# A change to a kernel

A Trainium2 kernel in Tile. Each change is traced through the code before it is run; then its result is given, and at the end why.

## The inputs

From the reference program:

~~~python
kernel_name = 'mk_macaron_d1_jaxref_r8_b2c473'
_drawn_inputs = setup_inputs
def setup_inputs(seed: int=0):
    np.random.seed(seed)
    _w = jnp.asarray
    def _L0_attn_setup():
        import jax, jax.numpy as jnp
        import numpy as np
        HIDDEN = 512
        HEAD_DIM = 128
        N_Q_HEADS = 32
        N_KV_HEADS = 8
        SLIDING_WINDOW = 128
        ROPE_THETA = 10000.0
        BATCH, SEQ = (1, 256)
        def _rope(t, pos):
            d = t.shape[-1]
            half = d // 2
            inv_freq = ROPE_THETA ** (-jnp.arange(half, dtype=jnp.float32) / half)
            ang = pos[:, None].astype(jnp.float32) * inv_freq[None, :]
            cos = jnp.cos(ang)[None, :, None, :]
            sin = jnp.sin(ang)[None, :, None, :]
            t1, t2 = (t[..., :half], t[..., half:])
            return jnp.concatenate([t1 * cos - t2 * sin, t1 * sin + t2 * cos], axis=-1)
        key = jax.random.key(seed)
        ks = jax.random.split(key, 5)
        w_scale = HIDDEN ** (-0.5)
        return {'x': jax.random.normal(ks[0], (BATCH, SEQ, HIDDEN), jnp.float32), 'wq': jax.random.normal(ks[1], (HIDDEN, N_Q_HEADS * HEAD_DIM), jnp.float32) * w_scale, 'wk': jax.random.normal(ks[2], (HIDDEN, N_KV_HEADS * HEAD_DIM), jnp.float32) * w_scale, 'wv': jax.random.normal(ks[3], (HIDDEN, N_KV_HEADS * HEAD_DIM), jnp.float32) * w_scale, 'wo': jax.random.normal(ks[4], (N_Q_HEADS * HEAD_DIM, HIDDEN), jnp.float32) * w_scale}
    _L0_attn_in = _L0_attn_setup()
    def _L0_ffn_setup():
        import jax, jax.numpy as jnp
        import numpy as np
        B, S, D, O, E, R = (2, 512, 512, 512, 8, 16)
        TOP_K = 2
        SCALING = 32.0 / 16.0
        key = jax.random.key(seed)
        k = jax.random.split(key, 6)
        x = jax.random.normal(k[0], (B, S, D), dtype=jnp.float32)
        W_base = jax.random.normal(k[1], (O, D), dtype=jnp.float32) * 0.02
        b_base = jax.random.normal(k[2], (O,), dtype=jnp.float32) * 0.02
        W_router = jax.random.normal(k[3], (E, D), dtype=jnp.float32) * 0.01
        lora_A = jax.random.normal(k[4], (E, R, D), dtype=jnp.float32) * (1.0 / np.sqrt(D))
        lora_B = jax.random.normal(k[5], (E, O, R), dtype=jnp.float32) * 0.02
        return {'x': x, 'W_base': W_base, 'b_base': b_base, 'W_router': W_router, 'lora_A': lora_A, 'lora_B': lora_B}
    _L0_ffn_in = _L0_ffn_setup()
    _d = {'L0_attn_x': _L0_attn_in['x'], 'L0_attn_wq': _L0_attn_in['wq'], 'L0_attn_wk': _L0_attn_in['wk'], 'L0_attn_wv': _L0_attn_in['wv'], 'L0_attn_wo': _L0_attn_in['wo'], 'L0_ffn_W_base': _L0_ffn_in['W_base'], 'L0_ffn_b_base': _L0_ffn_in['b_base'], 'L0_ffn_W_router': _L0_ffn_in['W_router'], 'L0_ffn_lora_A': _L0_ffn_in['lora_A'], 'L0_ffn_lora_B': _L0_ffn_in['lora_B']}
    _x0 = _d['L0_attn_x']
    _d['L0_attn_x'] = jax.random.normal(jax.random.fold_in(jax.random.key(seed), 1), (4, 256, 512), dtype=_x0.dtype)
    del _x0
    return _d
def setup_inputs(seed=0):
    import zlib
    import numpy as np
    out = dict(_drawn_inputs(seed))
    spreads = {}
    factors = {}
    for name, (base, spread) in spreads.items():
        noise = np.random.default_rng([zlib.crc32(name.encode()), seed]).standard_normal(out[name].shape)
        drawn = base * np.exp(spread * noise) if base else spread * noise
        out[name] = jnp.asarray(drawn.astype(out[name].dtype))
    for name, factor in factors.items():
        out[name] = (out[name] * factor).astype(out[name].dtype)
    return out
~~~

## The kernel

This version passes the check below.

~~~python
from collections import deque
from contextlib import ExitStack
import numpy as np
import concourse.bass as bass
import concourse.tile as tile
from concourse import mybir
from concourse.bass import ts
from concourse.masks import make_identity
from concourse._compat import with_exitstack
F32 = mybir.dt.float32
AF = mybir.ActivationFunctionType
ALU = mybir.AluOpType
AX = mybir.AxisListType
P = 128
B, S, D = 4, 256, 512
T = B * S
NT = T // P
NH, NKV, HD = 32, 8, 128
G = NH // NKV
E, R = 8, 16
KC = D // P
NHALF = 2
TH = T // NHALF
TPH = NT // NHALF
BPH = B // NHALF
BLK = 32
NB = P // BLK
EPS = 1e-5
SCALING = 32.0 / 16.0
SM_SCALE = HD ** -0.5
NEG = -3.0e38
@with_exitstack
def macaron_kernel(
    ctx: ExitStack,
    tc: tile.TileContext,
    x: bass.AP,
    wq: bass.AP,
    wk: bass.AP,
    wv: bass.AP,
    wo: bass.AP,
    w_base: bass.AP,
    b_base: bass.AP,
    w_ar: bass.AP,
    w_b: bass.AP,
    cos: bass.AP,
    sin: bass.AP,
    out: bass.AP,
):
    nc = tc.nc
    const = ctx.enter_context(tc.tile_pool(name="const", bufs=1))
    sb = ctx.enter_context(tc.tile_pool(name="sb", bufs=2))
    ps = ctx.enter_context(tc.tile_pool(name="ps", bufs=2, space=bass.MemoryType.PSUM))
    def mm_bank(name):
        return ps.tile([P, 512], F32, tag="mm", bufs=4, name=name)
    def score_bank(name):
        return ps.tile([P, 512], F32, tag="s", bufs=4, name=name)
    xt = [const.tile([P, D], F32, tag=f"x{t}", name=f"x{t}") for t in range(NT)]
    def load_x(*ts_):
        for t in ts_:
            nc.sync.dma_start(out=xt[t], in_=x[ts(t, P), :])
    load_x(0, 1)
    ar_sb = const.tile([P, KC, E * R + E], F32, name="ar_sb")
    nc.sync.dma_start(out=ar_sb, in_=w_ar.rearrange("(c p) f -> p c f", p=P))
    load_x(2, 3)
    wb_sb = const.tile([P, KC, D], F32, name="wb_sb")
    nc.sync.dma_start(out=wb_sb, in_=w_base.rearrange("(c p) f -> p c f", p=P))
    half_bias = const.tile([P, D], F32, name="half_bias")
    nc.sync.dma_start(out=half_bias, in_=b_base.partition_broadcast(P))
    load_x(4, 5, 6, 7)
    lb_sb = const.tile([E * R, D], F32, name="lb_sb")
    nc.sync.dma_start(out=lb_sb, in_=w_b)
    cos_sb = const.tile([HD, S], F32, name="cos_sb")
    nc.sync.dma_start(out=cos_sb, in_=cos[:, :S])
    sin_sb = const.tile([HD, S], F32, name="sin_sb")
    nc.sync.dma_start(out=sin_sb, in_=sin[:, :S])
    weights = {}
    def load_k(h, g):
        wk_g = sb.tile([P, KC, 2 * HD], F32, tag="wk", bufs=1, name=f"wk_{h}_{g}")
        nc.sync.dma_start(
            out=wk_g, in_=wk[:, ts(g // 2, 2 * HD)].rearrange("(c p) f -> p c f", p=P)
        )
        weights["k", h, g] = wk_g
    def load_q(h, g):
        wq_g = sb.tile([P, KC, G * HD], F32, tag="wq", bufs=1, name=f"wq_{h}_{g}")
        nc.sync.dma_start(out=wq_g, in_=wq[:, ts(g, G * HD)].rearrange("(c p) f -> p c f", p=P))
        weights["q", h, g] = wq_g
    def load_v(h, g):
        wv_g = sb.tile([P, KC, 2 * HD], F32, tag="wv", bufs=1, name=f"wv_{h}_{g}")
        nc.sync.dma_start(
            out=wv_g, in_=wv[:, ts(g // 2, 2 * HD)].rearrange("(c p) f -> p c f", p=P)
        )
        weights["v", h, g] = wv_g
    def sums_a(a11, a12, a21, a22, s2, s3, s4):
        for dst, p, q, op in (
            (s3, a11, a21, ALU.subtract), (a21, a21, a22, ALU.add),
            (s2, a21, a11, ALU.subtract), (s4, a12, s2, ALU.subtract),
        ):
            nc.gpsimd.tensor_tensor(dst, p, q, op)
        return a11, a12, s4, a22, a21, s2, s3
    def sums_b(b11, b12, b21, b22, t1, t2, t3, t4):
        for dst, p, q in ((t3, b22, b12), (t1, b12, b11), (t2, b22, t1), (t4, b21, t2)):
            nc.gpsimd.tensor_tensor(dst, p, q, ALU.subtract)
        return b11, b21, b22, t4, t1, t2, t3
    def sum_weights(kind, h, g):
        w = weights[kind, h, g]
        n = w.shape[-1] // 2
        new = sb.tile([P, 3, 2, n], F32, tag=f"w{kind}s", bufs=1, name=f"w{kind}s_{h}_{g}")
        weights[kind + "s", h, g] = sums_a(
            w[:, :2, :n], w[:, 2:, :n], w[:, :2, n:], w[:, 2:, n:], *(new[:, i] for i in range(3))
        )
    def load_o(h, g):
        wo_g = sb.tile([P, G, D], F32, tag="wo", name=f"wo_{h}_{g}")
        nc.sync.dma_start(out=wo_g, in_=wo[ts(g, G * HD), :].rearrange("(c p) f -> p c f", p=P))
        weights["o", h, g] = wo_g
    def sum_o_weights(h, g):
        w = weights["o", h, g]
        new = sb.tile([P, 3, 2, D // 2], F32, tag="wos", bufs=1, name=f"wos_{h}_{g}")
        t1 = w[:, :2, D // 2 :]
        if (h, g) == groups[-1]:
            t1 = sb.tile([P, 3, 2, D // 2], F32, tag="wqs", bufs=1, name=f"wot_{h}_{g}")[:, 0]
        weights["os", h, g] = sums_b(
            w[:, :2, : D // 2], w[:, :2, D // 2 :], w[:, 2:, : D // 2], w[:, 2:, D // 2 :],
            t1, *(new[:, i] for i in range(3)),
        )
    eps = const.tile([P, 1], F32, name="eps")
    nc.gpsimd.memset(eps, EPS)
    root = const.tile([P, 1], F32, name="root")
    nc.scalar.activation(root, eps, AF.Sqrt)
    ident = const.tile([P, P], F32, name="ident")
    make_identity(nc, ident)
    idle = ps.tile([P, KC, P], F32, tag="s", bufs=4, name="idle")
    for n in range(16):
        nc.tensor.transpose(idle[:, n % KC, :], ident, ident)
    def by_heads(dst, make):
        make(dst, 0)
        other = sb.tile(list(dst.shape), F32, tag="by_heads", bufs=1, name=f"{dst.name}_hi")
        for j in range(1, G):
            make(other, j * BLK)
            nc.gpsimd.tensor_copy(dst[ts(j, BLK), :], other[ts(j, BLK), :])
    def fill_mask(dst, row):
        nc.gpsimd.memset(dst, 0.0)
        nc.gpsimd.affine_select(
            out=dst, in_=dst, compare_op=ALU.is_ge,
            fill=NEG, base=P - BLK - row, pattern=[[-1, P]], channel_multiplier=1,
        )
    mask = const.tile([P, P], F32, name="mask")
    by_heads(mask, fill_mask)
    def fill_pick(dst, row):
        nc.gpsimd.memset(dst, 1.0)
        nc.gpsimd.affine_select(
            out=dst, in_=dst, compare_op=ALU.is_ge,
            fill=0.0, base=P - BLK - row, pattern=[[-1, P + BLK]], channel_multiplier=1,
        )
    pick = const.tile([P, P + BLK], F32, name="pick")
    by_heads(pick, fill_pick)
    def picked(p):
        n = (2 * p + 2) * BLK
        w = pick[:, P - BLK - 2 * p * BLK :][:, :n].bitcast(mybir.dt.int32).unsqueeze(1)
        return bass.AP(tensor=w.tensor, offset=w.offset, ap=[w.ap[0], [-BLK, 2], w.ap[2]])
    probs = const.tile([P, 2 * NB, P], F32, name="probs")
    for e in range(NB - 1):
        nc.gpsimd.memset(probs[:, e, (e + 1) * BLK :], 0.0)
    old = const.tile([P, NB, BLK], F32, name="old")
    nc.gpsimd.memset(old, 1.0)
    nc.gpsimd.affine_select(
        out=old, in_=old, compare_op=ALU.is_gt,
        fill=0.0, base=0, pattern=[[-BLK, NB], [-1, BLK]], channel_multiplier=1,
    )
    new = const.tile([P, NB, BLK], F32, name="new")
    nc.gpsimd.tensor_scalar(new, old, -1.0, 1.0, ALU.mult, ALU.add)
    rank = const.tile([P, E], F32, name="rank")
    for e in range(E):
        nc.gpsimd.memset(rank[:, e : e + 1], float(E - e))
    nc.gpsimd.tensor_scalar(half_bias, half_bias, 0.5, None, ALU.mult)
    moments = {}
    def measure(t, tag):
        stats = sb.tile([P, nc.vector.BN_STATS_DIM], F32, tag="stats", bufs=4, name=f"st_{tag}_{t}")
        nc.vector.bn_stats(stats, xt[t])
        mv = sb.tile([P, nc.vector.BN_AGGR_DIM], F32, tag="mv", bufs=4, name=f"mv_{tag}_{t}")
        nc.vector.bn_aggr(mv, stats)
        std = sb.tile([P, 1], F32, tag="std", bufs=4, name=f"sd_{tag}_{t}")
        nc.scalar.activation(std, mv[:, 1:2], AF.Sqrt, bias=eps)
        moments[tag, t] = mv, std
    def scale(t, tag):
        if (tag, t) not in moments:
            measure(t, tag)
        mv, std = moments[tag, t]
        rstd = sb.tile([P, 1], F32, tag="rstd", bufs=4, name=f"rs_{tag}_{t}")
        nc.vector.reciprocal(rstd, std)
        xc = sb.tile([P, D], F32, tag="xc", bufs=3, name=f"xc_{tag}_{t}")
        if tag == "f1":
            shift = sb.tile([P, 1], F32, tag="shift", bufs=4, name=f"sh_{tag}_{t}")
            nc.vector.scalar_tensor_tensor(shift, mv[:, 0:1], -1.0, rstd, ALU.mult, ALU.mult)
            nc.scalar.activation(xc, xt[t], AF.Identity, bias=shift, scale=rstd)
        else:
            nc.vector.tensor_scalar(xc, xt[t], mv[:, 0:1], rstd, ALU.subtract, ALU.mult)
        moments[tag, t] = xc
    def norm(t, xn, i, tag, scaled=False):
        if not scaled:
            scale(t, tag)
        xc = moments[tag, t]
        pt = ps.tile([P, KC, P], F32, tag="s", bufs=4, name=f"pt_{tag}_{t}")
        for c in range(KC):
            nc.tensor.transpose(pt[:, c, :], xc[:, ts(c, P)], ident)
        nc.scalar.copy(xn[:, :, ts(i, P)], pt)
    def route(t0, n_tiles, hl, tag):
        def small(n, name):
            return sb.tile([P, n_tiles, n], F32, tag=name, bufs=1, name=f"{name}_{tag}_{t0}")
        def wide(a):
            return a.to_broadcast([P, n_tiles, E])
        logits = hl[:, :, E * R :]
        rk = rank.unsqueeze(1).to_broadcast([P, n_tiles, E])
        m1, m2, r1, r2 = (small(1, n) for n in ("m1", "m2", "r1", "r2"))
        l1, k1, s1, l2, k2, s2, pe = (small(E, n) for n in ("l1", "k1", "s1", "l2", "k2", "s2", "pe"))
        den = small(1, "den")
        v = nc.vector
        v.tensor_reduce(m1, logits, AX.X, ALU.max)
        v.tensor_tensor(l1, logits, wide(m1), ALU.subtract)
        nc.scalar.activation(pe, l1, AF.Exp)
        v.scalar_tensor_tensor(k1, l1, 0.0, rk, ALU.is_equal, ALU.mult)
        v.tensor_reduce(r1, k1, AX.X, ALU.max)
        v.tensor_tensor(s1, k1, wide(r1), ALU.is_equal)
        v.scalar_tensor_tensor(l2, s1, NEG, l1, ALU.mult, ALU.add)
        v.tensor_reduce(m2, l2, AX.X, ALU.max)
        v.tensor_tensor(k2, l2, wide(m2), ALU.is_equal)
        v.tensor_tensor(k2, k2, rk, ALU.mult)
        v.tensor_reduce(r2, k2, AX.X, ALU.max)
        v.tensor_tensor(s2, k2, wide(r2), ALU.is_equal)
        v.tensor_tensor(s1, s1, s2, ALU.add)
        v.tensor_tensor(pe, pe, s1, ALU.mult)
        v.tensor_reduce(den, pe, AX.X, ALU.add)
        v.reciprocal(den, den)
        v.scalar_tensor_tensor(pe, pe, SCALING, wide(den), ALU.mult, ALU.mult)
        for i in range(n_tiles):
            ha = hl[:, i, : E * R].rearrange("p (e r) -> p e r", e=E)
            nc.gpsimd.tensor_tensor(ha, ha, pe[:, i, :].unsqueeze(2).to_broadcast([P, E, R]), ALU.mult)
    def ffn(tiles, tag, then):
        n, t0 = len(tiles), tiles[0]
        xf, po, state = {}, {}, {}
        def x_of(i, c):
            return xf[i // 2][:, c, ts(i % 2, P)]
        def enter(i, scaled=False):
            if i % 2 == 0:
                xf[i // 2] = sb.tile(
                    [P, KC, 2 * P], F32, tag="oT", bufs=4, name=f"xn_{tag}_{tiles[i]}"
                )
            norm(tiles[i], xf[i // 2], i % 2, tag, scaled)
        def look(i):
            measure(tiles[i], tag)
        def shape(i):
            scale(tiles[i], tag)
        def turn(i):
            enter(i, scaled=True)
        def narrow(i):
            t = tiles[i]
            if i == 0:
                state["hl"] = sb.tile([P, TPH, E * R + E], F32, tag="hl", name=f"hl_{tag}_{t0}")[:, :n, :]
            pa = score_bank(f"pa_{tag}_{t}")
            for c in range(KC):
                nc.tensor.matmul(
                    pa[:, : E * R + E], x_of(i, c), ar_sb[:, c, :],
                    start=(c == 0), stop=(c == KC - 1),
                )
            nc.scalar.copy(state["hl"][:, i, :], pa[:, : E * R + E])
            nc.gpsimd.tensor_tensor(xt[t], xt[t], half_bias, ALU.add)
        def shares():
            route(t0, n, state["hl"], tag)
        def base(i, chunks=range(KC)):
            if chunks[0] == 0:
                po[i] = mm_bank(f"po_{tag}_{tiles[i]}")
            for c in chunks:
                nc.tensor.matmul(po[i], x_of(i, c), wb_sb[:, c, :], start=(c == 0), stop=False)
        def gated():
            hl = state["hl"]
            pt = ps.tile([P, n, P], F32, tag="s", bufs=4, name=f"ph_{tag}_{t0}")
            for i in range(n):
                nc.tensor.transpose(pt[:, i, :], hl[:, i, : E * R], ident)
            state["ht"] = sb.tile([P, TPH, P], F32, tag="ht", bufs=1, name=f"ht_{tag}_{t0}")
            nc.scalar.copy(state["ht"][:, :n, :], pt)
        def leave(i):
            out, t = po.pop(i), tiles[i]
            nc.tensor.matmul(out, state["ht"][:, i, :], lb_sb, start=False, stop=True)
            nc.vector.scalar_tensor_tensor(xt[t], out, 0.5, xt[t], ALU.mult, ALU.add)
            then(t)
        steps = {
            "M": look, "X": shape, "T": turn, "N": enter, "A": narrow, "R": shares, "G": gated,
            "B": base, "H": lambda i: base(i, range(KC // 2)), "K": lambda i: base(i, range(KC // 2, KC)),
            "L": leave,
        }
        return lambda s: steps[s[0]](*(int(i) for i in s[1:]))
    qT, kT, vS, xs, z, total = {}, {}, {}, {}, {}, {}
    def rope(dst, src, name, view=lambda t: t, later=None):
        a = sb.tile([HD, TH], F32, tag="ra", name=f"ra_{name}")
        b = sb.tile([HD, TH], F32, tag="rb", name=f"rb_{name}")
        half, n = HD // 2, TH // S
        def twice(t):
            return t.rearrange("p (n s) -> p n s", n=n)
        def angle(t):
            return t.unsqueeze(1).to_broadcast([t.shape[0], n, S])
        nc.vector.tensor_tensor(twice(a), twice(src), angle(cos_sb), ALU.mult)
        for o, i in ((0, half), (half, 0)):
            nc.vector.tensor_tensor(
                twice(b[o : o + half, :]), twice(src[i : i + half, :]),
                angle(sin_sb[o : o + half, :]), ALU.mult,
            )
        def close():
            nc.gpsimd.tensor_tensor(dst, view(a), view(b), ALU.add)
        close() if later is None else later.append(close)
    def sum_tokens(h, *engines):
        sums = sb.tile([P, 4, 2, S], F32, tag="xs", bufs=1, name=f"xs_{h}")
        (b11, b12), (b21, b22) = ((xa[h][:, c : c + 2, :S], xa[h][:, c : c + 2, S:]) for c in (0, 2))
        t1, t2, t3, t4 = (sums[:, i] for i in range(4))
        xs[h] = (b11, b21, b22, t4, t1, t2, t3)
        return {
            n: lambda engine=engine, ops=ops: engine.tensor_tensor(*ops, ALU.subtract)
            for n, engine, ops in zip(
                range(1, 5), engines,
                ((t1, b12, b11), (t2, b22, t1), (t3, b22, b12), (t4, b21, t2)),
            )
        }
    def add(dst, bank, other):
        nc.vector.tensor_tensor(dst, bank, other, ALU.add)
    def temp(name, at):
        return sb.tile([HD, TH], F32, tag=name, bufs=1, name=f"{name}_{at}")
    def queries(h, g, copy, later=None):
        state = {}
        qT[h, g] = sb.tile([HD, BPH, S // BLK, G, BLK], F32, tag="qT", name=f"qT_{h}_{g}")
        def product(n, bank=None):
            w, x = weights["qs", h, g][n - 1], xs[h][n - 1]
            new = bank is None
            if new:
                bank = mm_bank(f"q{n}_{h}_{g}")
            for j in range(2):
                for c in range(2):
                    nc.tensor.matmul(
                        bank[:, ts(j, S)], w[:, c, ts(j, HD)], x[:, c, :],
                        start=(new and j == 0 and c == 0), stop=(c == 1), skip_group_check=True,
                    )
            return bank
        def turn(b, j, src, later=None):
            rope(
                qT[h, g][:, b, :, j : j + 2, :], src, f"q_{h}_{g}_{b}_{j}",
                lambda t: t.rearrange("p (j e q) -> p e j q", j=2, q=BLK), later,
            )
        def first():
            state["p1"] = product(1)
            state["p1c"] = temp("p1c", f"q_{h}_{g}")
            copy(state["p1c"], state["p1"])
        def sixth():
            state["p6"], state["u2"] = product(6), temp("u2", f"q_{h}_{g}")
            add(state["u2"], state["p6"], state["p1c"])
        def seventh():
            state["p7"], state["v1"] = product(7), temp("v1", f"q_{h}_{g}")
            add(state["v1"], state["p7"], state["u2"])
        def fifth():
            state["p5"] = product(5)
            add(state["p6"], state["p5"], state["v1"])
            turn(1, 2, state["p6"])
        def second():
            turn(0, 0, product(2, state["p1"]))
        def fourth():
            bank = product(4, state["p7"])
            add(bank, bank, state["u2"])
            turn(0, 2, bank)
        def third():
            product(3, state["p5"])
            add(state["p5"], state["p5"], state["u2"])
            turn(1, 0, state["p5"], later)
        return {"1": first, "2": second, "3": third, "4": fourth, "5": fifth, "6": sixth, "7": seventh}
    def keys(h, g):
        x, w = xs[h], weights["ks", h, g]
        banks = [mm_bank(f"k{n}_{h}_{g}").rearrange("p (b s) -> p b s", b=BPH) for n in range(2)]
        (c11, c12), (c21, c22) = ((bank[:, 0, :], bank[:, 1, :]) for bank in banks)
        p1c, u2, v1 = (temp(n, f"k_{h}_{g}")[:, :S] for n in ("p1c", "u2", "v1"))
        def product(n, dst, start=False):
            for c in range(2):
                nc.tensor.matmul(
                    dst, w[n - 1][:, c, :], x[n - 1][:, c, :],
                    start=(start and c == 0), stop=(c == 1), skip_group_check=True,
                )
        for i in range(2):
            kT[h, g + i] = sb.tile([HD, TH], F32, tag="kT", bufs=3, name=f"kT_{h}_{g + i}")
        def first():
            product(1, c11, True)
            nc.scalar.copy(p1c, c11)
            product(6, c22, True)
        def both():
            add(u2, c22, p1c)
        def second():
            product(5, c12)
            add(v1, c12, u2)
            product(7, c21)
            add(c22, c21, v1)
        def others():
            product(2, c11)
            product(4, c21)
            add(c21, c21, u2)
            rope(kT[h, g + 1], banks[1].rearrange("p b s -> p (b s)"), f"k_{h}_{g + 1}")
            product(3, c12)
            add(c12, c12, u2)
            rope(kT[h, g], banks[0].rearrange("p b s -> p (b s)"), f"k_{h}_{g}")
        return first, both, second, others
    def project_values(h, g):
        x, w = xs[h], weights["vs", h, g]
        dst = sb.tile([P, TPH, 2 * HD], F32, tag="v", name=f"v_{h}_{g}")
        vS[h, g] = dst
        banks = [mm_bank(f"v{n}_{h}_{g}").rearrange("p (b i f) -> p b i f", b=BPH, i=2) for n in range(2)]
        (c11, c12), (c21, c22) = ((bank[:, 0], bank[:, 1]) for bank in banks)
        (v11, v12), (v21, v22) = (
            (dst[:, :2, cols], dst[:, 2:, cols]) for cols in (slice(0, HD), slice(HD, 2 * HD))
        )
        p1c, u2, v1 = (
            temp(n, f"v_{h}_{g}")[:, :S].rearrange("p (i f) -> p i f", i=2) for n in ("p1c", "u2", "v1")
        )
        def product(n, bank, start=False):
            for i in range(2):
                for c in range(2):
                    nc.tensor.matmul(
                        bank[:, i, :], x[n - 1][:, c, ts(i, P)], w[n - 1][:, c, :],
                        start=(start and i == 0 and c == 0), stop=(c == 1), skip_group_check=True,
                    )
        def first():
            product(1, c11, True)
            nc.scalar.copy(p1c, c11)
            product(6, c22, True)
        def both():
            add(u2, c22, p1c)
        def second():
            product(5, c12)
            add(v1, c12, u2)
            product(7, c21)
            add(v22, c21, v1)
        def others():
            product(2, c11)
            product(4, c21)
            add(v21, c21, u2)
            product(3, c12)
            nc.scalar.copy(v11, c11)
            add(v12, c12, u2)
        return first, both, second, others
    def project_v(h, g, i):
        if i == 0:
            vS[h, g] = sb.tile([P, TPH, 2 * HD], F32, tag="v", name=f"v_{h}_{g}")
        pv = mm_bank(f"pv_{h}_{g}_{i}")
        for c in range(KC):
            nc.tensor.matmul(
                pv[:, : 2 * HD], xa[h][:, c, ts(i, P)], weights["v", h, g][:, c, :],
                start=(c == 0), stop=(c == KC - 1),
            )
        nc.scalar.copy(vS[h, g][:, i, :], pv[:, : 2 * HD])
    def scores(h, g, b):
        o = b * S
        q, k = qT[h, g][:, b], kT[h, g]
        pr = probs
        mx = sb.tile([P, 2 * NB], F32, tag="mx", bufs=3, name=f"mx_{h}_{g}_{b}")
        sm = sb.tile([P, 2 * NB], F32, tag="sm", bufs=3, name=f"sm_{h}_{g}_{b}")
        pa = score_bank(f"sa_{h}_{g}_{b}").rearrange("p (c k) -> p c k", k=P)
        for e in range(NB):
            n = (e + 1) * BLK
            nc.tensor.matmul(pa[:, e, :n], q[:, e], k[:, o : o + n], start=True, stop=True)
        for e in range(NB):
            n = (e + 1) * BLK
            nc.vector.tensor_tensor_reduce(
                pr[:, e, :n], pa[:, e, :n], mask[:, P - n :], SM_SCALE, -3.4e38,
                ALU.add, ALU.max, mx[:, e : e + 1],
            )
        pairs = []
        for p in range(NB // 2):
            pb = score_bank(f"sb_{h}_{g}_{b}_{p}")
            for r in range(2):
                m = 2 * p + r
                at = r * P + m * BLK
                nc.tensor.matmul(
                    pb[:, at : at + P + BLK], q[:, NB + m],
                    k[:, o + m * BLK : o + m * BLK + P + BLK], start=True, stop=True,
                )
            w = picked(p)
            n = w.shape[-1]
            pb = pb.rearrange("p (r k) -> p r k", k=P)
            nc.vector.copy_predicated(pb[:, :2, :n], w, pb[:, 1:3, :n])
            pb = pb[:, :2, :]
            nc.vector.tensor_reduce(mx[:, NB + 2 * p : NB + 2 * p + 2], pb, AX.X, ALU.max)
            pairs.append(pb)
        return pr, mx, sm, pairs, f"{h}_{g}_{b}"
    def exponentials(pr, mx, sm, pairs, name):
        nm = sb.tile([P, 2 * NB], F32, tag="nm", bufs=3, name=f"nm_{name}")
        nc.vector.tensor_scalar(nm[:, :NB], mx[:, :NB], -1.0, None, ALU.mult)
        nc.vector.tensor_scalar(nm[:, NB:], mx[:, NB:], -SM_SCALE, None, ALU.mult)
        for n in range(2 * NB):
            keys_of = min(n + 1, NB) * BLK
            src, scale = (
                (pr[:, n, :], 1.0) if n < NB else (pairs[(n - NB) // 2][:, n % 2, :], SM_SCALE)
            )
            nc.scalar.activation(
                pr[:, n, :keys_of], src[:, :keys_of], AF.Exp, bias=nm[:, n : n + 1], scale=scale,
                accum_out=sm[:, n : n + 1],
            )
    def normalize(pr, sm):
        nc.vector.reciprocal(sm, sm)
        for n in range(0, 2 * NB, NB):
            w = pr[:, n : n + NB, :]
            nc.gpsimd.tensor_tensor(
                w, w, sm[:, n : n + NB].unsqueeze(2).to_broadcast([P, NB, P]), ALU.mult
            )
    def transposes(h, g, b, pr):
        def turn(n0, name):
            pt = ps.tile([P, NB, G, BLK], F32, tag="s", bufs=4, name=f"{name}_{h}_{g}_{b}")
            for e in range(NB):
                nc.tensor.transpose(pt[:, e, :, :], pr[:, n0 + e, :], ident)
            return pt
        p0 = sb.tile([P, NB, G, BLK], F32, tag="p0", bufs=1, name=f"p0_{h}_{g}_{b}")
        nc.scalar.copy(p0, turn(0, "t0"))
        pt = turn(NB, "t1")
        parts = []
        for n, w in enumerate((old, new)):
            part = sb.tile([P, NB, G, BLK], F32, tag=f"p1{n}", bufs=1, name=f"p1{n}_{h}_{g}_{b}")
            nc.vector.tensor_tensor(
                part, pt, w.unsqueeze(2).to_broadcast([P, NB, G, BLK]), ALU.mult
            )
            parts.append(part)
        return p0, parts
    def values(h, g, b, p0, p1):
        oT = sb.tile([HD, G, S], F32, tag="oT", bufs=4, name=f"oT_{h}_{g}_{b}")
        v = vS[h, g - g % 2]
        cols = ts(g % 2, HD)
        for i, parts in enumerate(([p0], p1)):
            po = mm_bank(f"o{'ab'[i]}_{h}_{g}_{b}")
            for n, part in enumerate(parts):
                nc.tensor.matmul(
                    po, v[:, 2 * b + n, cols], part, start=(n == 0), stop=(n == len(parts) - 1)
                )
            nc.scalar.copy(
                oT[:, :, ts(i, P)].rearrange("p j (e q) -> p e j q", e=NB),
                po.rearrange("p (e j q) -> p e j q", e=NB, j=G),
            )
        return oT
    def outputs(h, g, b, oT):
        t = h * TPH + 2 * b
        new = sb.tile([HD, 3, 2, P], F32, tag="oTs", name=f"oTs_{h}_{g}_{b}")
        lhs = sums_a(
            oT[:, :2, :P], oT[:, 2:, :P], oT[:, :2, P:], oT[:, 2:, P:], *(new[:, i] for i in range(3))
        )
        if g == 0:
            for n in (16, 75):
                z[n, b] = sb.tile([P, D], F32, tag=f"z{n}", name=f"z{n}_{h}_{b}")
        def product(which, dst):
            py = mm_bank(f"y_{h}_{g}_{b}_{which[0]}")
            for i, n in enumerate(which):
                for c in range(2):
                    nc.tensor.matmul(
                        py[:, ts(i, D // 2)], lhs[n - 1][:, c, :], weights["os", h, g][n - 1][:, c, :],
                        start=(i == 0 and c == 0), stop=(c == 1), skip_group_check=True,
                    )
            if g == 0 and dst in (16, 75):
                nc.scalar.copy(z[dst, b], py)
            elif dst in (16, 75):
                end = (h, g + (b == BPH - 1)) == groups[-1] or (g == NKV - 1)
                nc.vector.tensor_tensor(py if end else z[dst, b], py, z[dst, b], ALU.add)
                if end:
                    total[dst, b] = py
                    if dst == 16:
                        nc.scalar.copy(z[dst, b], py)
            else:
                dst = xt[t + dst][:, : len(which) * D // 2]
                nc.vector.tensor_tensor(dst, py[:, : len(which) * D // 2], dst, ALU.add)
        return [
            lambda which=which, dst=dst: product(which, dst)
            for which, dst in (((4,), 1), ((1, 6), 16), ((2, 3), 0), ((7, 5), 75))
        ]
    def add_sums(h, b):
        t = h * TPH + 2 * b
        s16, s75, z16 = total[16, b], total[75, b], z[16, b]
        x0, x1 = xt[t], xt[t + 1]
        lo, hi = slice(0, D // 2), slice(D // 2, D)
        for dst, other in (
            (s16[:, hi], z16[:, lo]), (x0, s16), (s75[:, lo], z16[:, lo]), (s75[:, lo], z16[:, hi]),
            (x0[:, hi], s75[:, hi]), (x1, s75), (x1[:, hi], s75[:, lo]),
        ):
            nc.vector.tensor_tensor(dst, other, dst, ALU.add)
    def out_project(h, g, b, i, oT):
        t = h * TPH + 2 * b + i
        py = mm_bank(f"y_{g}_{t}")
        for j in range(G):
            nc.tensor.matmul(
                py, oT[:, j, ts(i, P)], weights["o", h, g][:, j, :], start=(j == 0), stop=(j == G - 1)
            )
        nc.vector.tensor_tensor(xt[t], py, xt[t], ALU.add)
    groups = [(h, g) for h in range(NHALF) for g in range(NKV)]
    units = [(h, g, b) for h, g in groups for b in range(BPH)]
    load_k(*groups[0])
    load_q(*groups[0])
    load_v(*groups[0])
    load_o(*groups[0])
    xa = [None] * NHALF
    def norm_attn(t, scaled=False):
        h, i = divmod(t, TPH)
        if i == 0:
            xa[h] = sb.tile([P, KC, TH], F32, tag="xa", name=f"xa_{h}")
        norm(t, xa[h], i, "a", scaled)
    def store(t):
        nc.sync.dma_start(out=out[ts(t, P), :], in_=xt[t])
    def tiles(h, b0, n):
        t0 = h * TPH + 2 * b0
        return list(range(t0, t0 + 2 * n))
    behind = deque()
    def norm_later(t):
        behind.append(t)
        if t >= TPH:
            measure(t, "a")
        elif len(behind) > 1:
            norm_attn(behind.popleft())
    halves = [ffn(tiles(h, 0, BPH), "f1", norm_later) for h in range(NHALF)]
    ctx.enter_context(tc.manual_schedule(engines={mybir.EngineType.Pool}))
    with tc.manual_schedule(engines={
        mybir.EngineType.PE, mybir.EngineType.DVE, mybir.EngineType.Activation
    }):
        for step in "M0 M1 X0 X1 T0 T1 M2 A0 X2 M3 A1 T2 X3 B0 T3 A2 B1 A3".split():
            halves[0](step)
    for h, order in (
        (0, "R B2"), (1, "N0 N1"), (0, "B3 G"), (1, "A0"),
        (0, "L0 L1"), (1, "A1 B0"), (0, "L2 L3"), (1, "N2 N3 A2 B1 A3 R"),
        (None, ""), (1, "B2 B3 G L0 L1 L2 L3"),
    ):
        if h is None:
            norm_attn(behind.popleft())
            tokens = sum_tokens(0, *(nc.vector,) * 4)
            for step in (1, 2, 3, 4):
                tokens[step]()
        for step in order.split():
            halves[h](step)
    sum_weights("k", *groups[0])
    sum_weights("q", *groups[0])
    for step in keys(*groups[0]):
        step()
    load_k(*groups[2])
    ends = []
    steps = queries(*groups[0], nc.scalar.copy, ends)
    for step in "1627543":
        steps[step]()
    load_q(*groups[1])
    sum_weights("q", *groups[1])
    ends.pop()()
    for i in range(2):
        project_v(0, 0, i)
    load_o(*groups[1])
    late, slow = deque(), {}
    def run(queue, n):
        for _ in range(min(n, len(queue))):
            queue.popleft()()
    loose = {
        9: ("", "", "", "", "0M0 0M1 1M0 1M1"), 5: ("", "", "", "", "0X0 0X1"), 4: ("0T0 0T1", "0A0 0A1", "", "0R"),
        3: ("0B0", "0B1", "0G 1X0 1X1"), 2: ("0L0 0L1 1T0 1T1", "1A0 1A1", "", "1R"),
        1: ("1B0 1B1", "", "1G 1L0 1L1"),
    }
    def fill(left, place):
        for step in (*loose.get(left, ()), "", "", "", "", "")[place].split():
            slow[int(step[0])](step[1:])
    last = units[-1]
    ctx.enter_context(
        tc.manual_schedule(engines={mybir.EngineType.Pool, mybir.EngineType.Activation})
    )
    in_order = ctx.enter_context(ExitStack())
    in_order.enter_context(
        tc.manual_schedule(engines={mybir.EngineType.PE, mybir.EngineType.DVE})
    )
    ahead = scores(*units[0])
    exponentials(*ahead)
    for u, (h, g, b) in enumerate(units):
        n = groups.index((h, g)) + 1
        left = len(units) - u
        if left == 3:
            in_order.close()
        if left < 4:
            normalize(ahead[0], ahead[2])
        fill(left, 0)
        parts = []
        def turn(at=(h, g, b), pr=ahead[0]):
            parts.extend(transposes(*at, pr))
        if b == 0 and n < len(groups):
            order = {0: "1nv2k6754t3w", 4: "1yn6a27cy5d4yte3yw"}.get(len(late), "1yyyynyw62754t3")
            steps = queries(*groups[n], nc.scalar.copy if len(late) == 5 else nc.vector.tensor_copy, ends)
            steps |= {
                "y": lambda: run(late, 1), "n": lambda: normalize(ahead[0], ahead[2]),
                "w": lambda: sum_o_weights(h, g), "v": lambda: project_v(0, 0, 2),
                "k": lambda: sum_weights("k", *groups[2]), "a": lambda: fill(left, 1),
                "t": turn, "c": None, "d": None, "e": None,
            }
            if g == NKV - 2 and h + 1 < NHALF:
                more_tokens = sum_tokens(h + 1, *(nc.gpsimd, nc.vector) * 2)
                steps |= {"c": more_tokens[3], "d": more_tokens[1], "e": more_tokens[2]}
            for step in order:
                if steps[step]:
                    steps[step]()
            ends.pop()()
        elif b == 1 and n + 1 < len(groups):
            both, second, others = begun
            both()
            run(late, 1)
            if g == NKV - 2 and h + 1 < NHALF:
                more_tokens[4]()
            second()
            normalize(ahead[0], ahead[2])
            if n % 2 == 1:
                sum_weights("v", *groups[n + 1])
            others()
            fill(left, 4)
            turned = [behind.popleft() for _ in range(2 if behind and n % 2 == 0 else 0)]
            for t in turned:
                scale(t, "a")
            if n % 2 == 0 and n + 2 < len(groups):
                sum_weights("k", *groups[n + 2])
            if n % 2 == 1 and n + 3 < len(groups):
                load_k(*groups[n + 3])
            elif n % 2 == 0 and n + 2 < len(groups):
                load_v(*groups[n + 2])
            run(late, len(late) - 1)
            for t in turned:
                norm_attn(t, scaled=True)
        else:
            run(late, len(late))
            fill(left, 1)
        if b == 1 and n + 1 < len(groups):
            sum_weights("q", *groups[n + 1])
        if b == 0 and n + 1 < len(groups):
            load_q(*groups[n + 1])
        if b == 0 and 1 < n < len(groups):
            load_o(*groups[n])
        if not parts:
            turn()
        fill(left, 2)
        run(late, len(late) - 1)
        if left > 1:
            ahead = scores(*units[u + 1])
        combine = late.popleft() if g == NKV - 1 and b == 1 and left > 1 else None
        run(late, len(late))
        if (h, g) == groups[-1] and b == 0:
            sum_o_weights(h, g)
        if u == 0:
            project_v(0, 0, 3)
            load_v(*groups[2])
        oT = values(h, g, b, *parts)
        if b == 0 and n + 1 < len(groups):
            first, *begun = keys(*groups[n + 1]) if n % 2 == 1 else project_values(*groups[n])
            first()
        if left > 1:
            exponentials(*ahead)
            if left == 2:
                nc.scalar.activation(root, eps, AF.Sqrt)
            if combine:
                combine()
            late.extend(outputs(h, g, b, oT))
        fill(left, 3)
        if (h, g) == groups[-1]:
            if b == 0:
                late.append(lambda: add_sums(h, 0))
        elif g == NKV - 1:
            late.append(lambda h=h, b=b: add_sums(h, b))
            slow[b] = ffn(tiles(h, b, 1), "f2", store)
        elif (h, g) == groups[-2] and b == BPH - 1:
            late.append(lambda h=h, b=b: add_sums(h, b))
    f2 = [ffn(tiles(last[0], b, 1), "f2", store) for b in range(BPH)]
    for n, order in (
        (0, "N0 N1"), (None, 0), (None, 1), (0, "A0 A1 R B0"), (1, "N0"), (0, "B1"),
        (1, "N1 A0 A1 R"), (0, "G L0 L1"), (1, "B0 G H1 L0 K1 L1"),
    ):
        if n is None:
            out_project(*last, order, oT)
        else:
            for step in order.split():
                f2[n](step)
def kernel(**inputs):
    import concourse.bacc as _bacc
    import concourse.tile as _tile
    from concourse import mybir as _mybir
    from concourse.bass_utils import run_bass_kernel_spmd as _run
    a = {n: np.asarray(v) for n, v in inputs.items()}
    lora_a = a["L0_ffn_lora_A"].reshape(E * R, D)
    half = HD // 2
    freq = np.float32(10000.0) ** (-np.arange(half, dtype=np.float32) / np.float32(half))
    ang = freq[:, None] * np.arange(S, dtype=np.float32)[None, :]
    cos = np.tile(np.cos(ang), (2, TH // S))
    sin = np.tile(np.concatenate([-np.sin(ang), np.sin(ang)]), (1, TH // S))
    host = {
        "x": a["L0_attn_x"].reshape(T, D),
        "wq": a["L0_attn_wq"],
        "wk": a["L0_attn_wk"],
        "wv": a["L0_attn_wv"],
        "wo": a["L0_attn_wo"],
        "w_base": a["L0_ffn_W_base"].T,
        "b_base": a["L0_ffn_b_base"],
        "w_ar": np.concatenate([lora_a, a["L0_ffn_W_router"]]).T,
        "w_b": a["L0_ffn_lora_B"].transpose(0, 2, 1).reshape(E * R, D),
        "cos": cos.astype(np.float32),
        "sin": sin.astype(np.float32),
    }
    nc = _bacc.Bacc("TRN2", target_bir_lowering=False, num_devices=1)
    arrays, args = {}, []
    for name, v in host.items():
        v = np.ascontiguousarray(v)
        arrays[f"in_{name}_dram"] = v
        args.append(
            nc.dram_tensor(f"in_{name}_dram", v.shape, _mybir.dt.from_np(v.dtype), kind="ExternalInput").ap()
        )
    args.append(nc.dram_tensor("out_0_dram", (T, D), F32, kind="ExternalOutput").ap())
    with _tile.TileContext(nc) as tc:
        macaron_kernel(tc, *args)
    r = _run(nc, [arrays], core_ids=[0])
    return r.results[0]["out_0_dram"].reshape(B, S, D)
~~~

## The check

Each version is built for the chip and then run in the instruction-level simulator with its race detector on. The run must end, and the outputs must be finite and agree with the reference within bounds. A version can fail by a data race, a semaphore race, a deadlock, NaN or inf, wrong values, a read of memory that it has not written, or a refusal by the build. The simulator fills memory that was never written with NaN and refuses most reads of bytes that still belong to an earlier tile. Tile gives a tile its slot at its first write; tiles of one tag take their slots in the order in which the code first writes them, while other ready work may be reordered; a deadlock over slots is found when the kernel is built.

## Change 1, to the kernel above

~~~diff
--- before.py
+++ after.py
@@ -129,7 +129,7 @@
     ident = const.tile([P, P], F32, name="ident")
     make_identity(nc, ident)
     idle = ps.tile([P, KC, P], F32, tag="s", bufs=4, name="idle")
-    for n in range(16):
+    for n in range(21):
         nc.tensor.transpose(idle[:, n % KC, :], ident, ident)
     def by_heads(dst, make):
         make(dst, 0)
@@ -604,44 +604,56 @@
         return list(range(t0, t0 + 2 * n))
     behind = deque()
     def norm_later(t):
-        behind.append(t)
         if t >= TPH:
-            measure(t, "a")
-        elif len(behind) > 1:
-            norm_attn(behind.popleft())
+            behind.append(t)
+        measure(t, "a")
     halves = [ffn(tiles(h, 0, BPH), "f1", norm_later) for h in range(NHALF)]
-    ctx.enter_context(tc.manual_schedule(engines={mybir.EngineType.Pool}))
-    with tc.manual_schedule(engines={
-        mybir.EngineType.PE, mybir.EngineType.DVE, mybir.EngineType.Activation
-    }):
-        for step in "M0 M1 X0 X1 T0 T1 M2 A0 X2 M3 A1 T2 X3 B0 T3 A2 B1 A3".split():
-            halves[0](step)
+    ctx.enter_context(
+        tc.manual_schedule(engines={mybir.EngineType.Pool, mybir.EngineType.Activation})
+    )
+    in_order = ctx.enter_context(ExitStack())
+    in_order.enter_context(
+        tc.manual_schedule(engines={mybir.EngineType.PE, mybir.EngineType.DVE})
+    )
+    def attn(step):
+        t = int(step[1:])
+        if step[0] == "X":
+            scale(t, "a")
+        else:
+            norm_attn(t, scaled=True)
     for h, order in (
-        (0, "R B2"), (1, "N0 N1"), (0, "B3 G"), (1, "A0"),
-        (0, "L0 L1"), (1, "A1 B0"), (0, "L2 L3"), (1, "N2 N3 A2 B1 A3 R"),
-        (None, ""), (1, "B2 B3 G L0 L1 L2 L3"),
+        (0, "M0 M1 X0 X1 T0 T1 M2 A0 X2 M3 A1 T2 X3 B0 T3 A2 A3"), (1, "M0 M1 X0 X1"), (0, "B1"),
+        (1, "T0 T1 M2 M3 X2"), (0, "R B2"), (1, "X3 T2 T3"), (0, "B3 G"), (1, "A0 A1 A2 A3"),
+        (0, "L0 L1 L2 L3"), (None, "X0 X1 X2"), (1, "B0"), (None, "T0 T1 X3"), (1, "R B1"),
+        (None, "T2 T3"), (1, "B2 B3 G"),
     ):
-        if h is None:
-            norm_attn(behind.popleft())
-            tokens = sum_tokens(0, *(nc.vector,) * 4)
-            for step in (1, 2, 3, 4):
-                tokens[step]()
         for step in order.split():
-            halves[h](step)
+            (attn if h is None else halves[h])(step)
+    tokens = sum_tokens(0, *(nc.vector,) * 4)
+    for step in (1, 2, 3, 4):
+        tokens[step]()
+    for step in "L0 L1 L2 L3".split():
+        halves[1](step)
     sum_weights("k", *groups[0])
     sum_weights("q", *groups[0])
-    for step in keys(*groups[0]):
-        step()
-    load_k(*groups[2])
+    first, both, second, others = keys(*groups[0])
     ends = []
     steps = queries(*groups[0], nc.scalar.copy, ends)
-    for step in "1627543":
+    first()
+    steps["1"]()
+    both()
+    second()
+    steps["6"]()
+    others()
+    load_k(*groups[2])
+    for step in "27453":
         steps[step]()
+        if step == "5":
+            project_v(0, 0, 0)
     load_q(*groups[1])
     sum_weights("q", *groups[1])
     ends.pop()()
-    for i in range(2):
-        project_v(0, 0, i)
+    project_v(0, 0, 1)
     load_o(*groups[1])
     late, slow = deque(), {}
     def run(queue, n):
@@ -656,13 +668,6 @@
         for step in (*loose.get(left, ()), "", "", "", "", "")[place].split():
             slow[int(step[0])](step[1:])
     last = units[-1]
-    ctx.enter_context(
-        tc.manual_schedule(engines={mybir.EngineType.Pool, mybir.EngineType.Activation})
-    )
-    in_order = ctx.enter_context(ExitStack())
-    in_order.enter_context(
-        tc.manual_schedule(engines={mybir.EngineType.PE, mybir.EngineType.DVE})
-    )
     ahead = scores(*units[0])
     exponentials(*ahead)
     for u, (h, g, b) in enumerate(units):
~~~

### Trace

1. Hunks in order.
 - Warm-up: `range(16)` becomes `range(21)`. It touches PSUM tile `idle`, tag "s".
 - `norm_later`: every tile is now measured under tag "a", and only tiles of 4 and above enter `behind`. It touches tags stats, mv and std, 4 slots each.
 - `manual_schedule` for Pool and Activation, and `in_order` for PE and DVE, now open before the first-FFN steps. The old block closed after A3 and the main loop reopened it.
 - `attn` and the new step table: tags xc (3), oT (4), xa (2), hl (2), ht (1), banks "mm" (4) and "s" (4).
 - - `sum_tokens(0, ...)` moves to directly before `L0 L1 L2 L3` of the second half.
 - The keys and queries of `groups[0]` are interleaved: temps p1c, u2 and v1 (bufs=1) and "mm" banks. `project_v(0,0,0)` moves after step 5.
 - The later `enter_context` pair is removed.

2. Warm-up. `idle[:, n % KC, :]` for n=16..20 gives 0,1,2,3,0, which is inside [P, 4, P]. Nothing reads `idle`, and these transposes do not accumulate. Harmless.

3. `behind`. Previously tile 3 was left over and popped by the `h is None` branch. Now tiles 0 to 3 never enter and are normalized by `attn`. After `L0..L3` of half 1 the deque is [4,5,6,7], as before. The loop pops two at n=2 and two at n=4.

4. mv and std, 4 slots each. First writes run f1 tiles 0..7, then a0..a3, then a4..a7. Does any of them wait on a reader placed later? f1 tiles 4,5 come after X0, X1. Tiles 6,7 come after X2, X3. a0..a3 are measured in half 0's L steps, after half 1's X3. a4..a7 are measured after `attn` X3. Every predecessor has been read in time.

5. xc, 3 slots. Tile 3 replaces tile 0, after T0. Tiles 4 and 5 replace 1 and 2, after all T steps of half 0. Tile 6 replaces 3. Tile 7 replaces 4, after half 1's T0. a0, a1, a2 replace 5, 6, 7, after half 1's T3. a3 replaces a0, and its X3 stands after `attn` T0. Each reader precedes the write.

6. oT, 4 slots: `xf` takes two per half, so four in all, with no reuse here. "mm": B0..B3 of half 0 fill four banks. Half 1's B0 follows `L0..L3` of half 0, whose `scalar_tensor_tensor` empties them. ht has one slot: half 1's G follows the last `leave` of half 0. hl has two slots for two halves. The route temporaries have one slot each, and half 1's R comes after half 0's route ops in order on DVE and Pool. "s": each bank is copied out by ACT directly after its PE writes.

7. `sum_tokens(0)` reads `xa[0]`, whose four column blocks are written by `attn` T0..T3, all earlier. `scale(t,"a")` finds the moments from `measure` in `norm_later`, so `norm_attn(t, scaled=True)` reads an xc that exists. Names and data hold.

8. Nesting. `in_order` is pushed after the Pool/Activation context, and `in_order.close()` at left == 3 closes the innermost one. The pairing is sound. The consequence is that PE, DVE, ACT and Pool all keep the written order through the keys/queries section, which formerly had only Pool fixed.

9. The interleave, slot by slot. Both sides use `temp`, `sb.tile([HD, TH], F32, tag=name, bufs=1, ...)`. `keys` makes `p1c, u2, v1` under names `k_0_0`, and `queries` makes the same tags under `q_0_0`. So each tag has one slot shared by the two.
 - `first()`: PE writes c11, ACT writes p1c(k), PE writes c22.
 - `steps["1"]()`: PE writes bank q1, then ACT runs `copy(state["p1c"], state["p1"])`, the first write of p1c(q). It needs p1c(k) released.
 - `both()`: DVE runs `add(u2, c22, p1c)`, the only reader of p1c(k).

10. Does p1c lock up? ACT stops at p1c(q) until the DVE add in `both()`. That add needs c22 from PE and p1c(k) from ACT, both issued ahead of the stop. DVE has no dependence on the blocked copy before it. So the add runs, the slot frees and ACT goes on. A stall only.

11. u2, run the same way. `both()` writes u2(k). `second()` has DVE `add(v1, c12, u2)` and `add(c22, c21, v1)`. Then `steps["6"]()` runs `state["p6"], state["u2"] = product(6), temp("u2", ...)` and `add(state["u2"], state["p6"], state["p1c"])`. This DVE instruction is the first write of u2(q). Is u2(k) finished by then? `others()`, called on the next line, still has `add(c21, c21, u2)` and `add(c12, c12, u2)`, both on `nc.vector`, both reading u2(k). So u2(k) can be released only after two DVE instructions that stand behind u2(q)'s write in DVE's written order.

12. Can anything break the circle? Another slot: no, bufs=1. Another engine: no, `add` is fixed to `nc.vector.tensor_tensor`. Reordering on DVE: `in_order` now covers DVE from before the step table and closes only at left == 3, so the two adds may not be pulled ahead. PE could issue `product(2, c11)` and `product(4, c21)`, but the adds stay behind the waiting instruction. The write waits for the release, the release for the adds, and the adds for the write. This needs no particular timing.

13. Was it hidden before? The old text ran all four steps of `keys` before `queries`, so u2(k) had no reader left when step 6 came. The main loop also runs `both`, `second`, `others` at b == 1 with no query step between them, so only this new place meets the circle.

14. Remaining places. v1: v1(k) is last read in `second()`, before step 7 writes v1(q). "mm": k0, k1, q1, q6 are four banks; step 7's bank follows `others()`, whose ropes empty k0 and k1. Order 2,7,4,5,3: step 4 reuses p7 after v1 has read it, and step 3 reuses p5 after `add(state["p6"], state["p5"], ...)`. `project_v(0,0,0)` takes q1's bank, whose rope reads come in step 2. No further fault.

15. Weighing. Values, data order and the other slots hold. One fault stands, certain on every schedule that keeps DVE's written order: the first write of u2 for the queries sits ahead of the last readers of u2 for the keys, with one slot. The cycle over slots should be found when the kernel is built, before any simulation. The remaining doubt is how strictly `manual_schedule` holds DVE to that order. Forecast: deadlock.

Verdict before the run: it deadlocks (chance of passing: 5 in 100).

### Result

The version deadlocked.

~~~text
DeadlockException: Deadlock detected!
Tile wq_0_1_747 (needed by I-748, InstDMACopy from kernel.py::85) is waiting for a slot of tag 'wq' of pool 'sb' (bufs=1); all of that tag's slots are held by wq_0_0_178.
Tile wv_0_2_925 (needed by I-926, InstDMACopy from kernel.py::89) is waiting for a slot of tag 'wv' of pool 'sb' (bufs=1); all of that tag's slots are held by wv_0_0_180.
Tile wo_0_2_1206 (needed by I-1207, InstDMACopy from kernel.py::113) is waiting for a slot of tag 'wo' of pool 'sb' (bufs=2); all of that tag's slots are held by wo_0_0_182, wo_0_1_761.
Tile u2_q_0_0_666 (needed by I-667, InstTensorTensor from kernel.py::322) is waiting for a slot of tag 'u2' of pool 'sb' (bufs=1); all of that tag's slots are held by u2_k_0_0_637.
Tile wk_0_4_1004 (needed by I-1005, InstDMACopy from kernel.py::79) is waiting for a slot of tag 'wk' of pool 'sb' (bufs=1); all of that tag's slots are held by wk_0_2_688.
Tile q7_0_0_700 (needed by I-701, InstMatmult from kernel.py::335) is waiting for a slot of tag 'mm' of pool 'ps' (bufs=4); all of that tag's slots are held by k0_0_0_634, k1_0_0_635, q1_0_0_647, q6_0_0_661.
If the tiles on a line above must be live at the same time, raise bufs= for their tag or give some of them another tag.
  line 810, in kernel: with _tile.TileContext(nc) as tc:
~~~

## Trying a fix

Step 11 found it, and steps 10 and 12 hold too: `u2_q_0_0_666`, needed by I-667 at `steps["6"]()`, waits for the one `u2` slot, held by `u2_k_0_0_637`, whose last adds stand in `others()`. The `q7_0_0_700` line follows, because `k0_0_0_634` waits for those adds too. Running `others()` first closes it.

~~~diff
--- before.py
+++ after.py
@@ -644,6 +644,6 @@
     both()
     second()
+    others()
     steps["6"]()
-    others()
     load_k(*groups[2])
     for step in "27453":
~~~

Both remaining reads of the keys' `u2` now precede its first write for the queries. The banks k0, k1, q1 and q6 are still four, and q7 can follow the key ropes. `p1c` stays held from step 1 to step 6, with no other writer between. The risk is a later slot cycle or race hidden by this build failure, since the fixed order now covers the whole early section; nothing recounted shows one. Chance of passing: 88 in 100.

The patched version passed the check.

The build met no slot cycle and the simulator reported no race; the patched version was not run on a chip. The patch cures the fault and keeps the rest of the interleaving. It gives up issuing the sixth query product ahead of the last three key products. Moving only the add of `sixth()` behind `others()` would be another place to mend; it was not tried.

## Why change 1 failed

The deciding rule, printed with the check, is that a tile gets its slot at its first write; with `bufs=1` that write needs every reader of the previous tile to be able to run first. Before the change, all four steps of `keys` were written ahead of every query step of this group, and only Pool was held to the written order there.

On a chip. The build stops while the instructions are being ordered, so no program exists and nothing reaches a chip.

The trace in hindsight. The forecast was right; steps 11 and 12 decided it. The result bears on the doubt in step 15: I-667 is named as waiting for its slot, and the adds that would free it were not moved ahead of it. It also agrees with step 10, since no line names p1c. Step 14's count of banks matches the holders that the message prints, and its orders for steps 2, 7, 4, 5 and 3 hold in the patched version, which keeps them.

To carry over. When two step sequences that share the slots of a tag are interleaved under a fixed engine order, check that no reader of the tile whose slot is to be reused has to wait for the first write of the new one, either by its place on the same engine or through a chain of waits over several engines. Do this for each shared tag, since here p1c only stalled while u2 closed a cycle.
